# A change to a kernel

A Trainium2 kernel in raw Bass. Each change is traced through the code before it is run; then its result is given, and at the end why.

## The inputs

From the reference program:

~~~python
kernel_name = 'mk_xattn_ffn_d4_seqx_r8_81a8c9'
~~~

The reference program's inputs, by name, type and shape:

~~~text
x: float32 [8, 128, 512]
ctx_4096: float32 [8, 128, 512]
itok_BxS2_0_2047: int32 [8, 128]
mask_1x1xSxS2_ff0: float32 [1, 1, 128, 128]
L0_xattn_Wq: float32 [512, 512]
L0_xattn_Wk: float32 [512, 128]
L0_xattn_Wv: float32 [512, 128]
L0_xattn_Wo: float32 [512, 512]
L0_ffn_gate_t: int32 [1792, 512]
L0_ffn_up_t: int32 [1792, 512]
L0_ffn_down_t: int32 [512, 1792]
L0_ffn_gate_s: float32 [1792]
L0_ffn_up_s: float32 [1792]
L0_ffn_down_s: float32 [512]
L1_xattn_Wq: float32 [512, 4096]
L1_xattn_Wk: float32 [512, 1024]
L1_xattn_Wv: float32 [512, 1024]
L1_xattn_Wo: float32 [4096, 512]
L1_xattn_q_norm_w: float32 [128]
L1_xattn_k_norm_w: float32 [128]
L1_ffn_router_w: float32 [8, 512]
L1_ffn_router_b: float32 [8]
L1_ffn_A: float32 [8, 16, 512]
L1_ffn_Bm: float32 [8, 512, 16]
L2_xattn_Wq: float32 [512, 512]
L2_xattn_Wk: float32 [512, 128]
L2_xattn_Wv: float32 [512, 128]
L2_xattn_Wo: float32 [512, 512]
L2_ffn_W_gate: float32 [512, 8]
L2_ffn_b_gate: float32 [8]
L2_ffn_W_e: float32 [8, 512, 512]
L2_ffn_b_e: float32 [8, 512]
L3_xattn_q_proj_w: float32 [4096, 512]
L3_xattn_k_proj_w: float32 [1024, 512]
L3_xattn_v_proj_w: float32 [1024, 512]
L3_xattn_o_proj_w: float32 [512, 4096]
L3_xattn_q_norm_w: float32 [128]
L3_xattn_k_norm_w: float32 [128]
L3_ffn_base_w: float32 [512, 512]
L3_ffn_base_b: float32 [512]
L3_ffn_A: float32 [64, 512]
L3_ffn_B: float32 [16, 512, 64]
L3_ffn_router_w: float32 [16, 512]
~~~

## The kernel

This version passes the check below. Parts that the changes do not touch are left out, as marked.

~~~python
from contextlib import ExitStack
import numpy as np
import concourse.bass as bass
from concourse import mybir
F32 = mybir.dt.float32
F16 = mybir.dt.float16
BF16 = mybir.dt.bfloat16
I32 = mybir.dt.int32
U32 = mybir.dt.uint32
ALU = mybir.AluOpType
ACT = mybir.ActivationFunctionType
AXX = mybir.AxisListType.X
P = 128
B = 8
S = 128
T = B * S
D = 512
DC = D // P
G = 8
HPG = 4
ND = 16
FF = 1792
FC = FF // P
FP = FC // 2
# ... lines 25 to 30 stand in the diff
WOUT = HPG * D
NORM_EPS = 1e-5
LOG_EXP = "natural_log_exp_and_others"
ROPE_THETA = 10000.0
# ... lines 35 to 85 left out
ITEMS = weight_items()
NUMBER = {(name, i): k for k, (name, i, *_rest) in enumerate(ITEMS)}
# ... lines 88 to 108 left out
def ffn2_tile(r):
    return (r // B, r % B) if r < 6 * B else (6 + r % 2, (r - 6 * B) // 2)
# ... lines 111 to 117 left out
def wide_pieces(n, s):
# ... lines 119 to 127 left out
    if n == 1 and s in (UNITS - 1, UNITS):
        return [(NUMBER["w_ffn3b", 1], 2 * (s - UNITS + 1)), (NUMBER["w_ffn3b", 1], 2 * (s - UNITS + 1) + 1)]
    return []
DOWN_LATE = [(FP - 1) * B - 2, (FP - 1) * B - 1, FP * B - 4, FP * B - 3, FP * B - 2, FP * B - 1]
DOWN_BANK = [0, 1, 2, 3, 1, 2]
# ... lines 133 to 140 stand in the diff
    return sum(len(t) for t in LN_GROUPS[:n]) + g
def build(nc, ins, out):
    ctx = ExitStack()
    with ctx:
# ... lines 145 to 150 left out
        xnT_hi, xnT_lo = sb("xnT_hi", [DC, T], F16), sb("xnT_lo", [DC, T], F16)
        ctxT_hi, ctxT_lo = sb("ctxT_hi", [DC, T], F16), sb("ctxT_lo", [DC, T], F16)
        const = sb("const", [NCONST], F32)
        expert_b = sb("expert_b", [8, D], F32)
        wgate2 = sb("wgate2", [DC * 8], F32)
        wgate2_hi, wgate2_lo = sb("wgate2_hi", [DC * 8], F16), sb("wgate2_lo", [DC * 8], F16)
        pos = sb("pos", [B], I32)
        raw = sb("raw", [2, QKV], F32)
        wa_hi, wa_lo = sb("wa_hi", [2, QKV], F16), sb("wa_lo", [2, QKV], F16)
        wo_hi, wo_lo = sb("wo_hi", [2, WOUT], F16), sb("wo_lo", [2, WOUT], F16)
# ... lines 161 to 196 left out
        hid = sb("hid", [2, D], F32)
# ... lines 198 to 212 left out
        def p_ring(j):
            k = j % 4
            hi, lo = (pT_hi, pT_lo) if k < 2 else (qT_hi, qT_lo)
            return probs[:, k // 2, k % 2 * 512:(k % 2 + 1) * 512], hi[:, k % 2, :], lo[:, k % 2, :]
        on = masked
        silu = rope_ab
        xn_slot = [xn[:, 0, :], xn[:, 1, :], hid[:, 0, :], hid[:, 1, :]]
        flow_slot = [probs[:, k // 2, k % 2 * 512:(k % 2 + 1) * 512] for k in range(4)]
        hid_hi, hid_lo = (t[:, :, :].rearrange("p s (c t) -> p s c t", c=2) for t in (bd_hi, bd_lo))
        ytmp = xn
        logits = sb("logits", [B, 16], F32)
# ... lines 224 to 231 left out
        pick_a, pick_b, route = sb("pick_a", [B, 16], F32), sb("pick_b", [B, 16], F32), sb("route", [B, 16], F32)
# ... lines 233 to 237 left out
        def q_bank(p):
            return bank[S0 if p in (1, 3) else Q]
        def sum_bank(p):
            return bank[S1 if p < 3 else Y if p < 5 else O]
        def quad(q):
# ... lines 243 to 251 stand in the diff
            return bank[(S0, KV, PT0, PT1)[g % 4] if b == 0 else (S0, KV)[g % 2]]
        def o_bank(t):
            return bank[(S1, O, Y)[t % 3]]
        def halves16(q):
            return bank[q][:, :].bitcast(F16)
        def c(name):
            a, b = COLS[name]
            return const[:, a:b]
        ident = c("ident")
# ... lines 261 to 265 left out
        def split_to(k, p):
            hi, lo = (wa_hi, wa_lo) if ITEMS[k][3] == "qkv" else (wo_hi, wo_lo)
            return hi[:, ITEMS[k][4] % 2, piece_of(k, p)], lo[:, ITEMS[k][4] % 2, piece_of(k, p)]
        x_loaded = [sem(f"x_loaded{i}") for i in range(4)]
        const_loaded, expert_b_loaded, pos_loaded, wgate2_loaded = (
            sem(n) for n in ("const_loaded", "expert_b_loaded", "pos_loaded", "wgate2_loaded"))
# ... lines 272 to 274 left out
        ctx_hi_split, ctx_split, wgate2_split = sem("ctx_hi_split"), sem("ctx_split"), sem("wgate2_split")
# ... lines 276 to 278 left out
        ln_aggr, ln_est, ln_act, ln_newton, ln_shift, ln_norm, ln_T, ln_hi, ln_lo = (
            sem(n) for n in ("ln_aggr", "ln_est", "ln_act", "ln_newton", "ln_shift", "ln_norm", "ln_T", "ln_hi", "ln_lo"))
# ... lines 281 to 291 left out
        (nb_vhi, nb_qhi, nb_khi, nb_qst_a, nb_kst, nb_ohi, ng_exp) = (
            sem(n) for n in ("nb_vhi", "nb_qhi", "nb_khi", "nb_qst_a", "nb_kst", "nb_ohi", "ng_exp"))
# ... lines 294 to 300 left out
        f0_gu, f0_y, f0_silu, f0_hid, f0_split, down_scaled, f0_add = (
            sem("f0_" + n) for n in ("gu", "y", "silu", "hid", "split", "down_scaled", "add"))
        f0_split_hi = sem("f0_split_hi")
        rt_z, rt_copy, rt_step, rt_exp, rt_done = (sem("rt_" + n) for n in ("z", "copy", "step", "exp", "done"))
        mx_mixed, mx_T, mx_hi, mx_lo, mx_y, mx_add, base_b_added = (
            sem("mx_" + n) for n in ("mixed", "T", "hi", "lo", "y", "add", "base_b_added"))
        e_y, e_tmp, e_relu, e_add = (sem("e_" + n) for n in ("y", "tmp", "relu", "add"))
# ... lines 308 to 336 left out
        def _(pool):
# ... lines 338 to 376 left out
            def narrow(n, rope):
                if rope:
                    roped_q(0)
                    q_lo(0)
                    roped_k(0)
                    k_lo(0)
                for j in range(-G, UNITS):
                    b, g = divmod(j, G)
                    f, p = b + 1, b + 2
                    if rope and g == 0 and 1 <= f < B:
                        roped_k(f)
                    if j >= 0:
                        probs_lo(n, j)
                    if g == 6 and f < B:
                        max_lo(n, f)
                    if rope and g == 0 and 1 <= f < B:
                        k_lo(f)
                    if rope and g == 6 and p < B:
                        roped_q(p)
                    if rope and g == 7 and p < B:
                        q_lo(p)
# ... lines 398 to 402 left out
            for h in range(2):
                pool.wait_ge(ctx_hi_split, h + 1)
                pool.tensor_tensor(ctxT_lo[:, :, h * 512:(h + 1) * 512], ctx_raw[h].rearrange("p (c t) -> p c t", c=DC),
                                   ctxT_hi[:, :, h * 512:(h + 1) * 512], ALU.subtract).then_inc(ctx_split, 1)
# ... lines 407 to 411 left out
            pool.tensor_scalar(wgate2[:, :], wgate2[:, :], WSCALE, 1.0, ALU.mult, ALU.mult).then_inc(wgate2_split, 1)
            pool.wait_ge(wgate2_split, 1)
            pool.tensor_tensor(wgate2_lo[:, :], wgate2[:, :], wgate2_hi[:, :], ALU.subtract).then_inc(wgate2_split, 1)
# ... lines 415 to 421 left out
        def _(pe):
            def passes(dst, pairs, start=True, stop=True):
                n = 3 * len(pairs)
                k = 0
                for lh, ll, rh, rl in pairs:
                    for l, r in ((lh, rh), (lh, rl), (ll, rh)):
                        mm = pe.matmul(dst, l, r, start=start and k == 0, stop=stop and k == n - 1)
                        k += 1
                return mm
            def tok(b):
                return slice(b * S, (b + 1) * S)
# ... lines 433 to 442 stand in the diff
                        pe.wait_ge(ln_lo, n * B + b - 3)
                    for k in range(DC):
                        mm = pe.transpose(bank[4 + b % 4][:, k * P:(k + 1) * P], xn_slot[b % 4][:, k * P:(k + 1) * P], ident)
                    mm.then_inc(ln_T, 1)
                    if early:
# ... lines 448 to 461 stand in the diff
                wkh = wa_hi[:, slot_a, 2048:QKV].rearrange("p (c n) -> p c n", c=DC)
                wkl = wa_lo[:, slot_a, 2048:QKV].rearrange("p (c n) -> p c n", c=DC)
                def proj_q(b, half):
                    if half == 0:
                        pe.wait_ge(ln_lo, 2 * n * 2 * B + b + 1)
# ... lines 467 to 581 left out
                def early(b):
                    if b == 3:
                        weights("w_qkv" + name, 0)
                    if b in (3, 4):
                        proj_q(0, b - 3)
                    if b == 5 and n == 1:
                        proj_kv(0)
# ... lines 589 to 596 left out
                for j in range(-G, UNITS + 4):
# ... lines 598 to 620 left out
                    if g == 6 and 1 <= b < B:
                        out_proj(b - 1, 0)
                    if g == 7 and f < B:
# ... lines 624 to 654 stand in the diff
                    if r in DOWN_LATE[:2]:
                        pe.wait_ge(f0_hid, 4 * FP - 1)
                    elif r in DOWN_LATE[-2:]:
# ... lines 658 to 660 left out
                    mm = passes(down_bank(r)[:, :],
                                [(hid_hi[:, j % 2, ch, tok(b)], hid_lo[:, j % 2, ch, tok(b)],
                                  wo_hi[:, slot, ch * 512:(ch + 1) * 512],
                                  wo_lo[:, slot, ch * 512:(ch + 1) * 512]) for ch in range(2)])
                    mm.then_inc(f0_y, 1)
# ... lines 666 to 680 stand in the diff
                    if v % 4 == 3:
                        pe.wait_ge(f0_gu, v + 1)
                        pe.sem_inc(qkv_used, 1)
                last = FP - 1
# ... lines 685 to 697 left out
                pe.wait_ge(f0_gu, 4 * FP)
# ... lines 699 to 852 left out
            def router(n, ln, wh, wl, cols):
                def logits_of(b):
                    pe.wait_ge(ln_lo, ln * B + b + 1)
                    mm = passes(bank[b][:, 0:cols], [(xnT_hi[:, k, tok(b)], xnT_lo[:, k, tok(b)], wh[:, k, :], wl[:, k, :])
                                                     for k in range(DC)])
                    mm.then_inc(rt_z, 1)
                def early(b):
                    if b >= 4:
                        logits_of(b - 4)
                normed(ln, early)
                pe.wait_ge(ln_lo, (ln + 1) * B)
                for b in range(4, B):
                    logits_of(b)
# ... lines 866 to 873 left out
            def ffn1():
                slot = ITEMS[NUMBER["w_ffn1", 0]][4] % 2
# ... lines 876 to 880 left out
                for b in range(B):
# ... lines 882 to 885 left out
                        pe.wait_ge(mx_add, b - 1)
                    hi, lo = mixT(0, b)
                    passes(bank[2 + b % 2][:, :], [(hi, lo, wa_hi[:, slot, 544:1056],
# ... lines 889 to 912 stand in the diff
                        pe.sem_inc(qkv_used, 1)
                for b in range(B):
                    expert(48 + 2 * b)
# ... lines 916 to 919 left out
            def ffn3():
                slot = ITEMS[NUMBER["w_ffn3a", 0]][4] % 2
                zh = wa_hi[:, slot, 2048:2368].rearrange("p (c n) -> p c n", c=DC)
                zl = wa_lo[:, slot, 2048:2368].rearrange("p (c n) -> p c n", c=DC)
                def logits_of(b):
                    if b == 0:
                        weights("w_ffn3a", 0)
                    pe.wait_ge(ln_lo, 7 * B + b + 1)
                    mm = passes(quad(b // 4)[:, b % 4, 0:80], [(xnT_hi[:, k, tok(b)], xnT_lo[:, k, tok(b)], zh[:, k, :],
                                                                zl[:, k, :]) for k in range(DC)])
                    if b % 4 == 3:
                        mm.then_inc(rt_z, 1)
                def early(b):
                    if b >= 3:
                        logits_of(b - 3)
# ... lines 935 to 949 left out
                for b in range(B):
# ... lines 951 to 953 left out
                    hi, lo = mixT(1, b)
                    passes(bank[2 + b % 6][:, :], [(hi[:, k * P:(k + 1) * P], lo[:, k * P:(k + 1) * P],
                                                    low[k // 4][0][:, k % 4 * D:(k % 4 + 1) * D],
                                                    low[k // 4][1][:, k % 4 * D:(k % 4 + 1) * D])
                                                   for k in range(8)], start=False).then_inc(mx_y, 1)
                    if b in (1, 2):
# ... lines 960 to 970 stand in the diff
        @block.scalar
        def _(act):
            def high(k, p):
                name, index, n, kind, slot, scaled = ITEMS[k]
                if p == 0:
# ... lines 976 to 979 left out
                    if slot >= 2:
                        act.wait_ge(qkv_used if kind == "qkv" else out_used, slot - 1)
                src, scale = landed(k, p)
                act.activation(split_to(k, p)[0], src, ACT.Copy, scale=scale).then_inc(hi_split, 1)
            def inverse_roots(n, g):
                lo, hi = LN_GROUPS[n][g]
                act.wait_ge(ln_est, ln_link(n, g) + 1)
                act.activation(ln_log[:, lo:hi], ln_a[:, lo:hi], ACT.Ln).then_inc(ln_act, 1)
                act.wait_ge(ln_act, 2 * ln_link(n, g) + 1)
                act.activation(ln_r0[:, lo:hi], ln_log[:, lo:hi], ACT.Exp, scale=-0.5).then_inc(ln_act, 1)
# ... lines 990 to 996 stand in the diff
                for b in range(lo, hi):
                    if b >= 4:
                        act.wait_ge(ln_T, n * B + b - 3)
                    act.activation(flow_slot[b % 4], x[:, b, :], ACT.Identity, bias=ln_b[:, b:b + 1],
                                   scale=ln_r[:, b:b + 1]).then_inc(ln_norm, 1)
            def norm_root(n):
                inverse_roots(n, 0)
                for b in range(B):
                    if b == 2:
                        inverse_roots(n, 1)
                    tile_high(n, b)
            def ctx_high(h):
                act.wait_ge(ctx_loaded[h], 16)
                act.activation(ctxT_hi[:, :, h * 512:(h + 1) * 512], ctx_raw[h].rearrange("p (c t) -> p c t", c=DC),
                               ACT.Copy).then_inc(ctx_hi_split, 1)
            def narrow(n, rope):
                def q_part(b):
# ... lines 1014 to 1016 left out
                    if rope:
                        act.wait_ge(nb_qn, b + 1)
                        src, scale = qn[:, :], 1.0
                    else:
                        act.wait_ge(nb_projq, BB + 1)
                        src, scale = bank[Q][:, :], 0.25 * UNSCALE
                    for slot in (0, 2):
                        op = act.activation(q_part_slots[:, slot], src.rearrange("p (m c d) -> p m c d", m=2, d=ND), ACT.Copy,
                                            scale=scale)
                    op.then_inc(nb_qhi, 1)
                def k_part(b):
# ... lines 1028 to 1030 left out
                    if rope:
                        act.wait_ge(nb_kn, b + 1)
                        src, scale = kn[:, 0:P], 1.0
                    else:
                        src, scale = bank[KV][:, 0:P], UNSCALE
                    for slot in (0, 1):
                        op = act.activation(k_part_slots[:, slot], src.rearrange("p (m c d) -> p m c d", m=2, d=ND), ACT.Copy,
                                            scale=scale)
                    op.then_inc(nb_khi, 1)
                def v_part(b):
# ... lines 1041 to 1046 left out
                    act.activation(vn_hi[:, b % 4, :, 0:ND], bank[KV][:, P:2 * P].rearrange("p (g d) -> p g d", d=ND), ACT.Copy,
                                   scale=UNSCALE).then_inc(nb_vhi, 1)
# ... lines 1049 to 1054 left out
                def max_hi(b):
# ... lines 1056 to 1060 left out
                    act.activation(max_slots[:, 0], src, ACT.Copy).then_inc(nb_max_hi, 1)
                def soft(j):
# ... lines 1063 to 1067 left out
                    p32, hi, lo = p_ring(j)
                    act.activation(p32, bank[PT0 + j % 2][:, :], ACT.Exp)
                    act.activation(hi, bank[PT0 + j % 2][:, :], ACT.Exp).then_inc(ng_exp, 1)
                def out_hi(b):
# ... lines 1072 to 1074 left out
                    act.activation(oT_hi[:, :], o_bank(2 * b + 1)[:, :], ACT.Copy).then_inc(nb_ohi, 1)
# ... lines 1076 to 1078 left out
                for j in range(-G, UNITS + 4):
# ... lines 1080 to 1088 left out
                    if g == 6 and f < B:
                        max_hi(f)
                    if g == (4 if b < B else 3) and b >= 1:
# ... lines 1092 to 1108 stand in the diff
                inverse_roots(2, 0)
                for b in range(4):
                    tile_high(2, b)
            def wide(n, tiles):
                width = tiles * S
                nr = 4 + tiles
                def queries(p):
# ... lines 1116 to 1119 left out
                    act.activation(sq_hi, q_bank(p)[:, :], ACT.Square, scale=UNSCALE).then_inc(w_sqq, 1)
                    act.activation(qh_hi[:, p // 4 % 2, p % 4 * 512:(p % 4 + 1) * 512], q_bank(p)[:, :], ACT.Copy,
                                   scale=w_comb[:, n:n + 1]).then_inc(w_qhi, 1)
                def root(chain, lo, hi):
                    act.activation(rms_log[:, lo:hi], rms_a[:, lo:hi], ACT.Ln).then_inc(w_log, 1)
                    act.wait_ge(w_log, n * CHAINS + chain)
                    act.activation(rms_r0[:, lo:hi], rms_log[:, lo:hi], ACT.Exp, scale=-0.5).then_inc(w_rms0, 1)
# ... lines 1127 to 1162 left out
                def step(s):
# ... lines 1164 to 1193 left out
                    def roots():
                        if has_k or has_q:
                            if has_k:
                                act.wait_ge(w_meank, U + 2)
                            else:
                                act.wait_ge(w_meanq, U + 5)
                            lo, hi = 0 if has_q else 4, nr if has_k else 4
                            act.activation(rms_log[:, lo:hi], rms_a[:, lo:hi], ACT.Ln).then_inc(w_log, 1)
                            act.wait_ge(w_log, chain)
                            act.activation(rms_r0[:, lo:hi], rms_log[:, lo:hi], ACT.Exp, scale=-0.5).then_inc(w_rms0, 1)
                    def out_hi():
                        if 1 <= s <= UNITS:
# ... lines 1206 to 1208 left out
                            act.activation(oT_hi[:, :], bank[O][:, :], ACT.Copy).then_inc(w_ohi, 1)
# ... lines 1210 to 1221 left out
                    if has_k:
                        act.wait_ge(w_kT, U + 2)
                        act.activation(kT_hi[:, 0:width], bank[KV][:, 0:width], ACT.Copy).then_inc(w_khi, 1)
# ... lines 1225 to 1233 left out
                prologue()
                for s in range(UNITS + 1):
                    step(s)
# ... lines 1237 to 1243 stand in the diff
                    for b in range(B):
                        act.wait_ge(rt_done, n * B + b + 1)
                        act.activation(down[:, b, 0:low], bank[b][:, E:E + low], ACT.Copy, scale=0.5 * UNSCALE).then_inc(rt_copy, 1)
                if soft:
                    act.wait_ge(rt_step, soft)
                    act.activation(expl[:, :, 0:E], rprob[:, :, 0:E], ACT.Exp).then_inc(rt_exp, 1)
            def mix(n, chunks):
                for b in range(B):
# ... lines 1252 to 1259 left out
                    if n == 0 and b < PIECES:
                        high(NUMBER["w_qkv2", 0], b)
            def ffn2():
# ... lines 1263 to 1268 stand in the diff
                for r in range(64):
                    e, b = ffn2_tile(r)
                    relu(r)
# ... lines 1272 to 1289 left out
            inverse_roots(0, 1)
            ctx_high(0)
            for b in range(B):
# ... lines 1293 to 1299 stand in the diff
            router(0, 8, 128, 2)
# ... lines 1301 to 1307 stand in the diff
            router(2, 16, 64, 21)
            mix(1, 8)
        @block.vector
        def _(dve):
            def low(k, p):
                dve.wait_ge(hi_split, PIECES * k + p + 1)
                src, scale = landed(k, p)
                hi, lo = split_to(k, p)
# ... lines 1316 to 1333 left out
            def variances(n, g):
                lo, hi = LN_GROUPS[n][g]
                dve.wait_ge(ln_stats, n * B + hi)
                for b in range(lo, hi):
                    dve.bn_aggr(mv[:, b, :], stats[:, b, :]).then_inc(ln_aggr, 1)
                dve.wait_ge(ln_aggr, n * B + hi)
                dve.tensor_scalar(ln_a[:, lo:hi], mv[:, lo:hi, 1], NORM_EPS, None, ALU.add).then_inc(ln_est, 1)
            def roots(n, g):
                lo, hi = LN_GROUPS[n][g]
                link = ln_link(n, g)
                dve.wait_ge(ln_est, link + 1)
                dve.wait_ge(ln_act, 2 * link + 2)
                newton(ln_a[:, lo:hi], ln_r0[:, lo:hi], ln_t[:, lo:hi], ln_r[:, lo:hi], ln_newton, 3 * link)
                dve.wait_ge(ln_newton, 3 * link + 3)
            def flow_roots(n, g):
                lo, hi = LN_GROUPS[n][g]
# ... lines 1350 to 1352 left out
            def norm_tile(n, b):
                if b >= 4:
                    dve.wait_ge(ln_T, n * B + b - 3)
                slot = (flow_slot if n == 2 else xn_slot)[b % 4]
                dve.tensor_scalar(slot, x[:, b, :], mv[:, b, 0:1], ln_r[:, b:b + 1], ALU.subtract,
                                  ALU.mult).then_inc(ln_norm, 1)
            def first_tiles(n):
                roots(n, 0)
                for b in range(4):
# ... lines 1362 to 1368 stand in the diff
                if n % 2 == 0:
                    first_tiles(n)
                low_part(n, 0)
                low_part(n, 1)
                norm_tile(n, 4)
                norm_tile(n, 5)
                low_part(n, 2)
                roots(n, 1)
                low_part(n, 3)
                norm_tile(n, 6)
                norm_tile(n, 7)
                for b in range(4, B):
                    low_part(n, b)
# ... lines 1382 to 1410 left out
            def narrow(n, rope):
# ... lines 1412 to 1489 left out
                def normalise(b, half):
# ... lines 1491 to 1498 left out
                    dve.tensor_tensor(heads(on[:, half * 256:(half + 1) * 256], 16), o[:, :, 0:ND],
                                      inv_total_n[:, half, :].unsqueeze(2).broadcast_to([P, 16, ND]), ALU.mult).then_inc(nb_on, 1)
                def out_lo(b):
                    dve.wait_ge(nb_ohi, n * B + b + 1)
                    dve.tensor_tensor(oT_lo[:, :], o_bank(2 * b + 1)[:, :], oT_hi[:, :], ALU.subtract).then_inc(nb_olo, 1)
                def add(b):
                    BB = n * B + b
                    dve.wait_ge(nb_out, BB + 1)
                    dve.scalar_tensor_tensor(x[:, b, :], o_bank(2 * b + 1)[:, :], UNSCALE, x[:, b, :], ALU.mult,
                                             ALU.add).then_inc(nb_y, 1)
# ... lines 1509 to 1512 left out
                for j in range(-G, UNITS + 5):
# ... lines 1514 to 1529 left out
                    if g == 6 and p < B:
                        q_part(p)
                    if g == 7 and 0 <= b < B:
# ... lines 1533 to 1563 stand in the diff
                    if r >= B:
                        dve.wait_ge(f0_add, down_link(r - B) + 1)
                    dve.scalar_tensor_tensor(x[:, b, :], down_bank(r)[:, :], UNSCALE, x[:, b, :], ALU.mult,
                                             ALU.add).then_inc(f0_add, 1)
                def finish(b):
                    r = (FP - 1) * B + b
# ... lines 1570 to 1576 stand in the diff
                        scale_down(FP - 1)
                    if v < 4 * FP - 2:
                        for k, p in ffn0_pieces(v):
                            low(k, p)
# ... lines 1581 to 1752 left out
            def route_link(op):
                rt[0] += 1
                op.then_inc(rt_step, 1)
                dve.wait_ge(rt_step, rt[0])
# ... lines 1757 to 1766 stand in the diff
                        dve.scalar_tensor_tensor(logits[:, b, 0:E], bank[b][:, 0:E], UNSCALE, bias, ALU.mult,
                                                 ALU.add).then_inc(rt_done, 1)
                    dve.wait_ge(rt_done, (n + 1) * B)
# ... lines 1770 to 1803 left out
            def mix(n, E, R, scale):
# ... lines 1805 to 1817 left out
                def mixed_low(b):
                    dve.wait_ge(mx_hi, n * B + b + 1)
                    hi, lo = mixT(n, b)
# ... lines 1821 to 1825 left out
                def add(b):
# ... lines 1827 to 1830 left out
                    dve.scalar_tensor_tensor(x[:, b, :], y, scale, x[:, b, :], ALU.mult, ALU.add).then_inc(mx_add, 1)
                blend(0)
                blend(1)
                for b in range(B + 1):
# ... lines 1835 to 1843 left out
                        tile_stats(b - 2, mx_add, b - 1)
                    if b == FIRST + 1 and n == 0:
                        variances(4, 0)
# ... lines 1847 to 1861 stand in the diff
                    if e >= 1:
                        dve.wait_ge(e_add, q if e == 7 else q - B + 1)
# ... lines 1864 to 1870 stand in the diff
                        tile_stats(b - 1, e_add, r)
                        if b % 2 == 0:
                            variances(6, b // 2 - 1)
# ... lines 1874 to 1910 left out
            dve.wait_ge(w_comb_ready, 2)
            dve.memset(ones16[:, :], 1.0)
            for m in range(2):
# ... lines 1914 to 1920 stand in the diff
            layer_norm(3)
            router(0, 8, c("router1_b"), 128, 1, 0.0)
# ... lines 1923 to 1929 stand in the diff
            layer_norm(7)
            router(2, 16, None, 64, 2, 1e-6)
            mix(1, 16, 64, UNSCALE)
# ... lines 1933 to 1994 left out
~~~

## The check

Each version is built for the chip and then run in the instruction-level simulator with its race detector on. The run must end, and the outputs must be finite and agree with the reference within bounds. A version can fail by a data race, a semaphore race, a deadlock, NaN or inf, wrong values, a read of memory that it has not written, or a refusal by the build. The simulator fills memory that was never written with NaN and refuses most reads of bytes that still belong to an earlier tile.

## Change 1, to the kernel above

~~~diff
--- before.py
+++ after.py
@@ -25,6 +25,7 @@
 UNITS = B * G
 FIRST = 6
 CHAINS = UNITS + 4
+ROUTED2 = 19
 WSCALE = 64.0
 UNSCALE = 1.0 / WSCALE
 QKV = DC * (HPG * P) + DC * 2 * P
@@ -133,8 +134,8 @@
 def down_link(r):
     first = (FP - 1) * B
     return r if r < first - 2 or r >= first + 4 else r + 4 if r < first else r - 2
-LN_GROUPS = [[(0, FIRST), (FIRST, B)]] * 2 + [[(0, 4), (4, 8)]] + [[(0, FIRST), (FIRST, B)]] * 3 + \
-            [[(0, 2), (2, 4), (4, 6), (6, 8)]] + [[(0, FIRST), (FIRST, B)]]
+LN_GROUPS = [[(0, FIRST), (FIRST, B)], [(0, 4), (4, 6), (6, 7), (7, 8)], [(0, 4), (4, 8)]] + [[(0, FIRST), (FIRST, B)]] * 2 + \
+            [[(0, 4), (4, 6), (6, 7), (7, 8)]] + [[(0, 2), (2, 4), (4, 6), (6, 8)]] + [[(0, FIRST), (FIRST, B)]]
 def flow_link(n, g):
     return 0 if n == 2 else 1 + g
 def ln_link(n, g):
@@ -243,9 +244,11 @@
             return bank[q][:, :].rearrange("p (b c) -> p b c", b=4)
         bank = [ctx.enter_context(nc.psum_tensor(f"bank{i}", [P, 512], F32)) for i in range(8)]
         Q, KV, S0, S1, PT0, PT1, O, Y = range(8)
+        def ln_bank(n, b):
+            return bank[(Q, KV, S0)[b % 3] if n in (1, 5) and b < 6 else 4 + b % 4]
         def gate_unit(v):
             j, ch, hf = v // 4, v // 2 % 2, v % 2
-            return (j, hf, ch) if j == FP - 1 else (j, ch, hf)
+            return (j, hf, ch) if j in (0, FP - 1) else (j, ch, hf)
         def down_bank(r):
             return bank[DOWN_BANK[DOWN_LATE.index(r)] if r in DOWN_LATE else 4 + r % 4]
         def s_bank(b, g):
@@ -433,10 +436,6 @@
             def normed(n, early=None):
                 for b in range(B):
                     pe.wait_ge(ln_norm, n * B + b + 1)
-                    if b == 2 and n in (1, 5):
-                        pe.wait_ge(nb_y, (n // 4 + 1) * B - 1)
-                    if b == 3 and n in (1, 5):
-                        pe.wait_ge(nb_on, 2 * (n // 4 + 1) * B - 1)
                     if b == 3 and n in (3, 7):
                         pe.wait_ge(w_y, (n // 4 + 1) * UNITS)
                     if b >= 4:
@@ -448,14 +447,18 @@
                         early(b)
             def turn_tile(n, b):
                 pe.wait_ge(ln_norm, n * B + b + 1)
-                if b >= 4:
+                if n in (1, 5):
+                    if 3 <= b < 6:
+                        pe.wait_ge(ln_lo, n * B + b - 2)
+                elif b >= 4:
                     pe.wait_ge(ln_lo, n * B + b - 3)
+                slot = (xn_slot if n in (1, 5) else flow_slot)[b % 4]
                 for k in range(DC):
-                    mm = pe.transpose(bank[4 + b % 4][:, k * P:(k + 1) * P], flow_slot[b % 4][:, k * P:(k + 1) * P], ident)
+                    mm = pe.transpose(ln_bank(n, b)[:, k * P:(k + 1) * P], slot[:, k * P:(k + 1) * P], ident)
                 mm.then_inc(ln_T, 1)
             def weights(name, i):
                 pe.wait_ge(split_done, NUMBER[name, i] + 1)
-            def narrow(n, name):
+            def narrow(n, name, filler):
                 slot_a, slot_o = ITEMS[NUMBER["w_qkv" + name, 0]][4] % 2, ITEMS[NUMBER["w_out" + name, 0]][4] % 2
                 wqh = wa_hi[:, slot_a, 0:2048].rearrange("p (c n) -> p c n", c=DC)
                 wql = wa_lo[:, slot_a, 0:2048].rearrange("p (c n) -> p c n", c=DC)
@@ -624,31 +627,43 @@
                         turn_max(f)
                     if g == 7 and p < B:
                         proj_kv(p)
+                    if b == B - 1 and g >= 3:
+                        turn_tile(4 * n + 1, g - 3)
+                    if b == B and g < 3:
+                        filler(g)
                     if g == 3 and b == B:
                         out_proj(b - 1, 0)
                         out_proj(b - 1, 1)
+            def gate_up(v, parts=(0, 1)):
+                j, ch, hf = gate_unit(v)
+                slot = ITEMS[NUMBER["w_ffn0", j]][4] % 2
+                if v % 4 == 0 and parts[0] == 0:
+                    weights("w_ffn0", j)
+                if v >= 2:
+                    pe.wait_ge(f0_hid, v - 1)
+                for part in parts:
+                    a = part * 1024 + ch * 512
+                    mm = passes(bank[2 * (v % 2) + part][:, :],
+                                [(wa_hi[:, slot, a + k * P:a + (k + 1) * P], wa_lo[:, slot, a + k * P:a + (k + 1) * P],
+                                  xnT_hi[:, k, hf * 512:(hf + 1) * 512], xnT_lo[:, k, hf * 512:(hf + 1) * 512])
+                                 for k in range(DC)])
+                if parts[-1] == 1:
+                    mm.then_inc(f0_gu, 1)
+            def ffn0_filler(k):
+                if k == 0:
+                    turn_tile(1, 5)
+                    pe.wait_ge(ln_lo, B + 5)
+                    gate_up(0, (0,))
+                if k == 2:
+                    turn_tile(1, 6)
+                    gate_up(0, (1,))
             def ffn0():
-                def gate_up(v, parts=(0, 1)):
-                    j, ch, hf = gate_unit(v)
-                    slot = ITEMS[NUMBER["w_ffn0", j]][4] % 2
-                    if v % 4 == 0 and parts[0] == 0:
-                        weights("w_ffn0", j)
-                    if v >= 2:
-                        pe.wait_ge(f0_hid, v - 1)
-                    for part in parts:
-                        a = part * 1024 + ch * 512
-                        mm = passes(bank[2 * (v % 2) + part][:, :],
-                                    [(wa_hi[:, slot, a + k * P:a + (k + 1) * P], wa_lo[:, slot, a + k * P:a + (k + 1) * P],
-                                      xnT_hi[:, k, hf * 512:(hf + 1) * 512], xnT_lo[:, k, hf * 512:(hf + 1) * 512])
-                                     for k in range(DC)])
-                    if parts[-1] == 1:
-                        mm.then_inc(f0_gu, 1)
                 def down_proj(j, b):
                     slot = ITEMS[NUMBER["w_ffn0d", j]][4] % 2
                     r = j * B + b
                     if b == 0:
                         weights("w_ffn0d", j)
-                    if j == FP - 1:
+                    if j in (0, FP - 1):
                         pe.wait_ge(f0_split, 4 * j + 2 + 2 * (b // 4))
                     elif b % 4 == 0:
                         pe.wait_ge(f0_split, 4 * j + 3 + b // 4)
@@ -666,15 +681,15 @@
                     if b == B - 1 and j < FP - 1:
                         pe.wait_ge(f0_y, down_link(r) + 1)
                         pe.sem_inc(out_used, 1)
-                def early(b):
-                    if b >= 6:
-                        pe.wait_ge(ln_lo, B + 4)
-                        gate_up(0, (b - 6,))
-                normed(1, early)
-                pe.wait_ge(ln_lo, 2 * B)
-                for v in range(4 * FP - 1):
-                    if v >= 1:
-                        gate_up(v)
+                pe.wait_ge(ln_lo, B + 6)
+                pe.wait_ge(nb_y, B)
+                gate_up(1, (0,))
+                turn_tile(1, 7)
+                gate_up(1, (1,))
+                for v in range(2, 4 * FP - 1):
+                    if v == 2:
+                        pe.wait_ge(ln_lo, 2 * B)
+                    gate_up(v)
                     if v >= 4:
                         down_proj(v // 4 - 1, 2 * (v % 4))
                         down_proj(v // 4 - 1, 2 * (v % 4) + 1)
@@ -889,24 +904,50 @@
                                                     wa_lo[:, slot, 544:1056])]).then_inc(mx_y, 1)
                 pe.wait_ge(mx_y, B)
                 pe.sem_inc(qkv_used, 1)
+            def expert(r):
+                e, b = ffn2_tile(r)
+                slot = ITEMS[NUMBER["w_ffn2", e]][4] % 2
+                hi, lo = (wo_hi, wo_lo) if e == 7 else (wa_hi, wa_lo)
+                wh = hi[:, slot, 0:2048].rearrange("p (c n) -> p c n", c=DC)
+                wl = lo[:, slot, 0:2048].rearrange("p (c n) -> p c n", c=DC)
+                if b == 0:
+                    weights("w_ffn2", e)
+                if r >= 4:
+                    pe.wait_ge(e_tmp, r - 3)
+                passes(bank[r % 4][:, :], [(xnT_hi[:, k, tok(b)], xnT_lo[:, k, tok(b)], wh[:, k, :], wl[:, k, :])
+                                           for k in range(DC)]).then_inc(e_y, 1)
+            def ffn2_filler(k):
+                if k == 0:
+                    turn_tile(5, 5)
+                    pe.wait_ge(ln_lo, 5 * B + 4)
+                    expert(0)
+                if k == 1:
+                    pe.wait_ge(wgate2_split, 2)
+                    pe.wait_ge(ng_exp, 2 * UNITS)
+                    for b in range(3):
+                        gate_logits(b)
+                if k == 2:
+                    turn_tile(5, 6)
+                    pe.wait_ge(ln_lo, 5 * B + 6)
+                    for b in range(3, 6):
+                        gate_logits(b)
+            def gate_logits(b):
+                wh = wgate2_hi[:, :].rearrange("p (c n) -> p c n", c=DC)
+                wl = wgate2_lo[:, :].rearrange("p (c n) -> p c n", c=DC)
+                mm = passes(quad(PT0)[:, b % 4, 8 * (b // 4):8 * (b // 4) + 8],
+                            [(xnT_hi[:, k, tok(b)], xnT_lo[:, k, tok(b)], wh[:, k, :], wl[:, k, :]) for k in range(DC)])
+                if b == B - 1:
+                    mm.then_inc(rt_z, 1)
             def ffn2():
-                pe.wait_ge(wgate2_split, 2)
-                router(1, 5, wgate2_hi[:, :].rearrange("p (c n) -> p c n", c=DC),
-                       wgate2_lo[:, :].rearrange("p (c n) -> p c n", c=DC), 8)
-                pe.wait_ge(rt_done, 2 * B)
-                def expert(r):
-                    e, b = ffn2_tile(r)
-                    slot = ITEMS[NUMBER["w_ffn2", e]][4] % 2
-                    hi, lo = (wo_hi, wo_lo) if e == 7 else (wa_hi, wa_lo)
-                    wh = hi[:, slot, 0:2048].rearrange("p (c n) -> p c n", c=DC)
-                    wl = lo[:, slot, 0:2048].rearrange("p (c n) -> p c n", c=DC)
-                    if b == 0:
-                        weights("w_ffn2", e)
-                    if r >= 4:
-                        pe.wait_ge(e_tmp, r - 3)
-                    passes(bank[r % 4][:, :], [(xnT_hi[:, k, tok(b)], xnT_lo[:, k, tok(b)], wh[:, k, :], wl[:, k, :])
-                                               for k in range(DC)]).then_inc(e_y, 1)
-                for r in range(48):
+                expert(1)
+                turn_tile(5, 7)
+                expert(2)
+                pe.wait_ge(ln_lo, 6 * B)
+                gate_logits(6)
+                gate_logits(7)
+                pe.wait_ge(nb_y, 2 * B)
+                expert(3)
+                for r in range(4, 48):
                     expert(r)
                     if r % B == B - 1:
                         pe.wait_ge(e_y, r + 1)
@@ -960,11 +1001,11 @@
                         pe.wait_ge(mx_add, B + b)
                         base(b + 5)
             pe.wait_ge(const_loaded, 16)
-            narrow(0, "0")
+            narrow(0, "0", ffn0_filler)
             ffn0()
             wide(0, 2, "1", 2)
             ffn1()
-            narrow(1, "2")
+            narrow(1, "2", ffn2_filler)
             ffn2()
             wide(1, 6, "3", 1)
             ffn3()
@@ -990,7 +1031,7 @@
             def tile_high(n, b):
                 act.wait_ge(ln_T, n * B + b + 1)
                 act.activation(xnT_hi[:, :, b * S:(b + 1) * S],
-                               bank[4 + b % 4][:, :].rearrange("p (c t) -> p c t", c=DC), ACT.Copy).then_inc(ln_hi, 1)
+                               ln_bank(n, b)[:, :].rearrange("p (c t) -> p c t", c=DC), ACT.Copy).then_inc(ln_hi, 1)
             def flow_norm(n, g):
                 lo, hi = LN_GROUPS[n][g]
                 act.wait_ge(ln_shift, flow_link(n, g) + 1)
@@ -1092,17 +1133,38 @@
                         out_hi(b - 1)
                     if g == (7 if rope else 6) and p < B:
                         q_part(p)
+                    ln = 4 * n + 1
+                    if b == B - 1:
+                        if g == 1:
+                            inverse_roots(ln, 0)
+                        if g >= 3:
+                            tile_high(ln, g - 3)
+                        if g == 4:
+                            inverse_roots(ln, 1)
+                    if b == B and g == 0:
+                        tile_high(ln, 5)
+                    if b == B and g == 1:
+                        inverse_roots(ln, 2)
                     for k, pc in narrow_pieces(n, j):
                         high(k, pc)
+                if n == 0:
+                    gate(0)
+                    act.preload_act_table_set(LOG_EXP)
+                tile_high(ln, 6)
+                inverse_roots(ln, 3)
+                tile_high(ln, 7)
+            def gate(v):
+                j, ch, hf = gate_unit(v)
+                act.wait_ge(f0_gu, v + 1)
+                if v >= 2:
+                    act.wait_ge(f0_hid, v - 1)
+                cc = 2 * j + ch
+                act.activation(silu[:, v % 2, :], bank[2 * (v % 2)][:, :], ACT.Silu,
+                               scale=c("gate_s")[:, cc:cc + 1]).then_inc(f0_silu, 1)
             def ffn0():
                 for v in range(4 * FP):
-                    j, ch, hf = gate_unit(v)
-                    act.wait_ge(f0_gu, v + 1)
-                    if v >= 2:
-                        act.wait_ge(f0_hid, v - 1)
-                    cc = 2 * j + ch
-                    act.activation(silu[:, v % 2, :], bank[2 * (v % 2)][:, :], ACT.Silu,
-                                   scale=c("gate_s")[:, cc:cc + 1]).then_inc(f0_silu, 1)
+                    if v:
+                        gate(v)
                     for k, p in ffn0_pieces(v):
                         high(k, p)
                 act.preload_act_table_set(LOG_EXP)
@@ -1237,7 +1299,7 @@
             def router(n, E, low, soft):
                 if n == 2:
                     for q in range(2):
-                        act.wait_ge(rt_done, 2 * B + q + 1)
+                        act.wait_ge(rt_done, B + q + 2)
                         act.activation(down[:, 4 * q:4 * q + 4, 0:low], quad(q)[:, :, E:E + low], ACT.Copy,
                                        scale=0.5 * UNSCALE).then_inc(rt_copy, 1)
                 elif low:
@@ -1263,6 +1325,8 @@
                 def relu(r):
                     e, b = ffn2_tile(r)
                     act.wait_ge(e_tmp, r + 1)
+                    if r == 0:
+                        act.wait_ge(rt_step, ROUTED2)
                     if r >= 2:
                         act.wait_ge(e_add, r - 1)
                     act.activation(hid[:, r % 2, :], ytmp[:, r % 2, :], ACT.Relu, scale=route[:, b, e:e + 1]).then_inc(e_relu, 1)
@@ -1293,7 +1357,6 @@
                 tile_high(0, b)
             ctx_high(1)
             narrow(0, True)
-            norm_root(1)
             ffn0()
             wide(0, 2)
             norm_root(3)
@@ -1301,7 +1364,6 @@
             mix(0, 1)
             norm_root(4)
             narrow(1, False)
-            norm_root(5)
             ffn2()
             wide(1, 1)
             norm_root(7)
@@ -1362,7 +1424,7 @@
                     norm_tile(n, b)
             def low_part(n, b):
                 dve.wait_ge(ln_hi, n * B + b + 1)
-                dve.tensor_tensor(xnT_lo[:, :, b * S:(b + 1) * S], bank[4 + b % 4][:, :].rearrange("p (c t) -> p c t", c=DC),
+                dve.tensor_tensor(xnT_lo[:, :, b * S:(b + 1) * S], ln_bank(n, b)[:, :].rearrange("p (c t) -> p c t", c=DC),
                                   xnT_hi[:, :, b * S:(b + 1) * S], ALU.subtract).then_inc(ln_lo, 1)
             def layer_norm(n):
                 variances(n, 1)
@@ -1533,31 +1595,59 @@
                         normalise(b, 0)
                     if g == 7 and f < B:
                         spread_max(f)
-                    if j == UNITS + 2:
-                        variances(4 * n + 1, 0)
-                        first_tiles(4 * n + 1)
+                    ln = 4 * n + 1
+                    if b == B - 1:
+                        if g == 0:
+                            variances(ln, 0)
+                        if g == 1:
+                            roots(ln, 0)
+                            norm_tile(ln, 0)
+                            variances(ln, 1)
+                        if 2 <= g <= 4:
+                            norm_tile(ln, g - 1)
+                        if g == 5:
+                            roots(ln, 1)
+                        if g in (5, 6):
+                            norm_tile(ln, g - 1)
+                        if g >= 3:
+                            low_part(ln, g - 3)
+                    if b == B and g == 0:
+                        low_part(ln, 5)
+                    if b == B and g == 1:
+                        variances(ln, 2)
+                        roots(ln, 2)
+                        norm_tile(ln, 6)
+                    if b == B and g == 3:
+                        low_part(ln, 6)
+                        if n == 0:
+                            hidden(0)
                     if g == 4 and b == B:
                         add(b - 1)
                     for k, pc in narrow_pieces(n, j - 1):
                         low(k, pc)
-                dve.wait_ge(nb_y, (n + 1) * B)
+                variances(ln, 3)
+                roots(ln, 3)
+                norm_tile(ln, 7)
+                low_part(ln, 7)
+            def hidden(v):
+                j, ch, hf = gate_unit(v)
+                cc = 2 * j + ch
+                dve.wait_ge(f0_silu, v + 1)
+                if v == 0:
+                    dve.wait_ge(ln_T, B + 7)
+                if v >= 2:
+                    dve.wait_ge(f0_split, v - 1)
+                dve.scalar_tensor_tensor(hid[:, v % 2, :], bank[2 * (v % 2) + 1][:, :], c("up_s")[:, cc:cc + 1],
+                                         silu[:, v % 2, :], ALU.mult, ALU.mult).then_inc(f0_hid, 1)
+                dve.wait_ge(f0_hid, v + 1)
+                if j >= 2:
+                    dve.wait_ge(f0_y, (j - 1) * B)
+                where = slice(hf * 512, (hf + 1) * 512)
+                dve.tensor_copy(hid_hi[:, j % 2, ch, where], hid[:, v % 2, :]).then_inc(f0_split_hi, 1)
+                dve.wait_ge(f0_split_hi, v + 1)
+                dve.tensor_tensor(hid_lo[:, j % 2, ch, where], hid[:, v % 2, :], hid_hi[:, j % 2, ch, where],
+                                  ALU.subtract).then_inc(f0_split, 1)
             def ffn0():
-                def hidden(v):
-                    j, ch, hf = gate_unit(v)
-                    cc = 2 * j + ch
-                    dve.wait_ge(f0_silu, v + 1)
-                    if v >= 2:
-                        dve.wait_ge(f0_split, v - 1)
-                    dve.scalar_tensor_tensor(hid[:, v % 2, :], bank[2 * (v % 2) + 1][:, :], c("up_s")[:, cc:cc + 1],
-                                             silu[:, v % 2, :], ALU.mult, ALU.mult).then_inc(f0_hid, 1)
-                    dve.wait_ge(f0_hid, v + 1)
-                    if j >= 2:
-                        dve.wait_ge(f0_y, (j - 1) * B)
-                    where = slice(hf * 512, (hf + 1) * 512)
-                    dve.tensor_copy(hid_hi[:, j % 2, ch, where], hid[:, v % 2, :]).then_inc(f0_split_hi, 1)
-                    dve.wait_ge(f0_split_hi, v + 1)
-                    dve.tensor_tensor(hid_lo[:, j % 2, ch, where], hid[:, v % 2, :], hid_hi[:, j % 2, ch, where],
-                                      ALU.subtract).then_inc(f0_split, 1)
                 def add(r):
                     b = r % B
                     dve.wait_ge(f0_y, down_link(r) + 1)
@@ -1570,7 +1660,8 @@
                     add(r)
                     tile_stats(b, f0_add, down_link(r) + 1)
                 for v in range(4 * FP - 1):
-                    hidden(v)
+                    if v:
+                        hidden(v)
                     if v % 4 == 1 and v < 4 * FP - 4:
                         scale_down(v // 4)
                     if v == 4 * FP - 4:
@@ -1757,10 +1848,17 @@
             def router(n, E, bias, low, soft, eps):
                 if n == 2:
                     for q in range(2):
-                        dve.wait_ge(rt_z, 2 * B + q + 1)
+                        dve.wait_ge(rt_z, B + q + 2)
                         dve.tensor_scalar(logits[:, 4 * q:4 * q + 4, 0:E], quad(q)[:, :, 0:E], UNSCALE, None,
                                           ALU.mult).then_inc(rt_done, 1)
-                    dve.wait_ge(rt_done, 2 * B + 2)
+                    dve.wait_ge(rt_done, B + 3)
+                elif n == 1:
+                    dve.wait_ge(rt_z, B + 1)
+                    for q in range(2):
+                        op = dve.scalar_tensor_tensor(logits[:, 4 * q:4 * q + 4, 0:E], quad(PT0)[:, :, 8 * q:8 * q + 8], UNSCALE,
+                                                      bias.unsqueeze(1).broadcast_to([P, 4, E]), ALU.mult, ALU.add)
+                    op.then_inc(rt_done, 1)
+                    dve.wait_ge(rt_done, B + 1)
                 else:
                     for b in range(B):
                         dve.wait_ge(rt_z, n * B + b + 1)
@@ -1847,15 +1945,14 @@
                 if n == 0:
                     tile_stats(B - 1, mx_add, B)
                 dve.wait_ge(mx_add, (n + 1) * B)
+            def bias(r):
+                e, b = ffn2_tile(r)
+                dve.wait_ge(e_y, r + 1)
+                if r >= 2:
+                    dve.wait_ge(e_relu, r - 1)
+                dve.scalar_tensor_tensor(ytmp[:, r % 2, :], bank[r % 4][:, :], UNSCALE, expert_b[:, e, :], ALU.mult,
+                                         ALU.add).then_inc(e_tmp, 1)
             def ffn2():
-                dve.wait_ge(expert_b_loaded, 16)
-                def bias(r):
-                    e, b = ffn2_tile(r)
-                    dve.wait_ge(e_y, r + 1)
-                    if r >= 2:
-                        dve.wait_ge(e_relu, r - 1)
-                    dve.scalar_tensor_tensor(ytmp[:, r % 2, :], bank[r % 4][:, :], UNSCALE, expert_b[:, e, :], ALU.mult,
-                                             ALU.add).then_inc(e_tmp, 1)
                 def add(q):
                     e, b = ffn2_tile(q)
                     dve.wait_ge(e_relu, q + 1)
@@ -1864,7 +1961,8 @@
                     dve.tensor_tensor(x[:, b, :], x[:, b, :], hid[:, q % 2, :], ALU.add).then_inc(e_add, 1)
                 for r in range(64):
                     e, b = ffn2_tile(r)
-                    bias(r)
+                    if r >= 2:
+                        bias(r)
                     if r >= 1:
                         add(r - 1)
                     if e == 6 and b >= 1:
@@ -1914,7 +2012,6 @@
                 dve.tensor_scalar(w_comb[:, m:m + 1], w_comb[:, m:m + 1], float(np.float32(1 / np.sqrt(P))), None,
                                   ALU.mult).then_inc(w_comb_ready, 1)
             narrow(0, True)
-            layer_norm(1)
             ffn0()
             dve.wait_ge(w_comb_ready, 4)
             wide(0, 2, 1e-6)
@@ -1923,7 +2020,9 @@
             mix(0, 8, 16, UNSCALE)
             layer_norm(4)
             narrow(1, False)
-            layer_norm(5)
+            dve.wait_ge(expert_b_loaded, 16)
+            bias(0)
+            bias(1)
             router(1, 8, c("router2_b"), 0, 0, 0.0)
             ffn2()
             wide(1, 1, 1e-5)
~~~

### Trace

1. The diff in order:
- `ROUTED2 = 19`, a wait value on `rt_step`.
- `LN_GROUPS` for norms 1 and 5 become (0,4), (4,6), (6,7), (7,8), which moves `ln_link`.
- `ln_bank` puts tiles 0..5 of norms 1 and 5 in Q, KV, S0 (banks 0, 1, 2) and tiles 6, 7 in banks 6, 7. `gate_unit` orders j = 0 by half first.
- PE `normed` loses two waits, `turn_tile` serves norms 1 and 5, and `narrow` takes fillers.
- PE `gate_up` moves out of `ffn0`, `down_proj` changes its `f0_split` waits, and the ffn0 head changes.
- PE `expert`, `gate_logits` and the ffn2 head; router 1 has one `rt_z` increment.
- ACT and DVE norm work moves into `narrow`, with `gate(0)` and `hidden(0)`.
- `rt_done` and `rt_z` counts change. `bias(0)` and `bias(1)` precede router 1, and `relu(0)` waits for `ROUTED2`.

2. Link counts. Each group adds one to `ln_est`, two to `ln_act` and three to `ln_newton`. Norm 0 has 2 groups, so norm 1 has links 2, 3, 4, 5 and norm 2 starts at 6. ACT issues `inverse_roots` 0, 1, 2, 3 in that order, and DVE issues `variances` and `roots` in the same order. Every `ln_link` wait comes from the same table, so the chain stays exact. `ln_aggr` waits for n*B+hi after increments over lo..hi: 12, 14, 15, 16 for norm 1. Exact.

3. Are Q, KV and S0 free during block b = 7? `s_bank` returns KV and S0 for later blocks. The printed loop runs a block ahead (`f = b + 1`, `p = b + 2`), with `turn_max(f)` and `spread_max(f)` only for f < B. The exact score lines are left out; the printed structure puts block 7's maxima in iteration b = 6. The first `turn_tile` (b = 7, g = 3) waits on `ln_norm`, whose DVE producer follows those reads on its queue.

4. Reuse of the three banks. Tile 3 writes Q after `ln_lo >= n*B+1`, tile 4 writes KV after +2, tile 5 writes S0 after +3. Each low follows its high through `ln_hi`, so both readers are finished. Tile 6 goes to bank 6 (O): `o_bank(13)` is O, read by `add(6)` before `variances(ln, 2)` can have its stats. Tile 7 goes to Y, which is `o_bank(14)`; its norm follows the block 7 normalisation and add. Closed.

5. Slots. `norm_tile(4)` to `norm_tile(7)` wait for `ln_T` n*B+1..+4, so each of the four slots is transposed before reuse. The aliases of `hid` inside `narrow` are in lines left out, so an earlier user cannot be settled there. `xnT` tiles are overwritten from b = 7, g = 3, while the last `proj_q` has p = 7 at b = 5.

6. Cycle search in block 7. DVE g = 0 forms variance group 0. ACT g = 1 takes its roots, DVE g = 1 finishes them and writes tile 0. PE g = 3 transposes it, ACT g = 3 copies, DVE g = 3 subtracts. Middle: DVE g = 5 `roots(ln, 1)` needs ACT g = 4, which needs tile 1, normalised at DVE g = 2. PE g = 6 tile 3 needs low 0 from DVE g = 3. Last: PE g = 7 tile 4 needs DVE g = 5. No wait points forwards.

7. Cycle search in the tail. PE `filler(0)` needs norm 5 (DVE g = 6), then `ln_lo` B+5, produced by DVE g = 7. PE `filler(2)` needs `norm_tile(6)` from DVE at UNITS+1, whose ACT roots are at UNITS+1. DVE at UNITS+3 waits `ln_hi` of tile 6. ACT issues that after `gate(0)`, which needs only `filler(2)`. `hidden(0)` then needs that same `gate(0)`. `add(7)` precedes `variances(ln, 3)`; ACT reaches its roots after `tile_high(ln, 6)`. PE waits `nb_y >= B` before `turn_tile(1, 7)`, but after `out_proj(7)`. This finds no cycle. The `narrow_pieces` schedule is left out, so the timing of the weights wait at UNITS remains unseen.

8. ffn0 operands. v = 0 is (ch 0, hf 0) and v = 1 is (ch 1, hf 0), so both read tiles 0..3. v = 2 reads tiles 4..7 after `ln_lo >= 2B`. Bank 0 is rewritten after `ln_lo` B+5 (tile 3 read), bank 1 after the same wait (tile 4), bank 2 after B+6 (tile 5), bank 3 after `nb_y >= B`; `o_bank(15)` is S1. All are covered.

9. Does `hidden(0)` overwrite tile 6, still being transposed in `hid[:, 0, :]`? The line `dve.wait_ge(ln_T, B + 7)` closes it. `hid[:, 1, :]` at v = 1 follows `low_part(ln, 7)`, hence transpose 7. `hid_hi` aliases `bd_hi`, whose PE readers precede `gate_up(0)`'s increment in PE order; the Trainium skill states that matmuls complete in program order.

10. `down_proj(0, b)` waits `f0_split` 2 for b < 4 and 4 for the rest. With half-first order, units 0, 1 cover both chunks of tiles 0..3 and units 2, 3 the rest. Middle j = 1 keeps 7 and 8, and last j = 6 keeps 26 and 28. Correct.

11. Router 1. `gate_logits(b)` writes columns 8*(b//4) onward of quarter b%4 in bank 4, after `ng_exp >= 2*UNITS`. Eight groups share a bank with `start=True` each. The Trainium skill's PSUM page says the start clears bits and not data, and no two groups are open together, so the values survive. DVE reads the quarters with columns 0:8 and 8:16 and a broadcast bias of [P,4,8], which matches.

12. Counts. `rt_z` is 8 after router 0, 9 after router 1, then 10 and 11: the waits are B+1 and B+q+2. `rt_done` is 8, 9, 10, 11, with waits B+1, B+q+2 and B+3. Is 19 right? ACT's third router waits `rt_step` 21 where the first waits 2, so 19 links precede it. `relu(0)` at 19 therefore follows router 1's links; the final write of `route` is in left-out lines.

13. ffn2 order. Experts 0, 1, 2 use banks 0, 1, 2 after `ln_lo` 5B+4, then 5B+6, and expert 3 uses bank 3 after `nb_y >= 2B`. Expert 4 waits `e_tmp >= 1` from `bias(0)`. `bias(0)` and `bias(1)` write `xn` slots 0, 1; their `e_y` waits follow the transposes of tiles 4, 5 in PE order. Router 1's `rt_z` wait needs `gate_logits(7)`, issued before expert 3 and free of `bias(2)`. `relu(0)` writes `hid` after ACT's own `tile_high(5, 7)`. Does `expert_b` get read early? Its load wait stands before `bias(0)`. Closed.

14. Names: `gate`, `hidden`, `bias` and `gate_logits` are all defined before their first call at run time, and `ln` is bound on every loop trip. Engines and memories of the operands are unchanged in kind.

15. No fault follows from the printed lines. The riskiest new access is `hidden(0)` writing `hid[:, 0, :]` beside tile 6's transpose, closed by `dve.wait_ge(ln_T, B + 7)`. The residual risk is in unprinted aliases of `hid` and in the piece schedule. The forecast is a pass.

Verdict before the run: it passes the check (chance of passing: 77 in 100).

### Result

The version passed the check.

## Why change 1 passed

A near version failed with a data race:

~~~text
RaceCondition: Single-core race (core 0)
WRITE(route) without proper synchronization with prior op READ(route) which is Activation instruction #1697, but this WRITE is only synchronized with Activation instructions through #1696.
Prior Instruction I-21920 : ACT Activation wait:S[e_tmp]>=1 out=[dt.float32@hid_set:[[1024, 128], [1, 512]]] in=[dt.float32@xn_set:[[1024, 128], [1, 512]], 0, dt.float32@route_set:[[128, 128], [1, 1]], 0] func=ActivationFunctionType.Relu  update:S[e_relu]++1
[cut]
~~~

From that version to this one (the hunks that bear on the fault; 8 others are left out):

~~~diff
--- before.py
+++ after.py
@@ -26,4 +26,5 @@
 FIRST = 6
 CHAINS = UNITS + 4
+ROUTED2 = 19
 WSCALE = 64.0
 UNSCALE = 1.0 / WSCALE
@@ -1306,4 +1326,6 @@
                     e, b = ffn2_tile(r)
                     act.wait_ge(e_tmp, r + 1)
+                    if r == 0:
+                        act.wait_ge(rt_step, ROUTED2)
                     if r >= 2:
                         act.wait_ge(e_add, r - 1)
~~~

The change puts `bias(0)` and `bias(1)` before `router(1, 8, c("router2_b"), 0, 0, 0.0)` on the Vector queue. `bias(0)` increments `e_tmp` while router 1 has yet to write `route`. Scalar's `relu(0)` waits for `e_tmp` and then reads `scale=route[:, b, e:e + 1]`, so `e_tmp` no longer shows that the routing weights are final.

The line that keeps it right is `act.wait_ge(rt_step, ROUTED2)` at `r == 0`, with `ROUTED2 = 19`. Later `relu` calls follow it on the same Scalar queue.

The near version lacks both lines. Its message names a WRITE of `route` not synchronized with the Activation read in I-21920, whose only wait is `S[e_tmp]>=1` and whose inputs are `xn_set` and `route_set`: that is `relu(0)`. The message does not name the writing instruction; it is likely one of router 1's.

In the kernel before the change, `bias(0)` stood inside `ffn2()`, after the router on the same queue, so `e_tmp >= 1` came behind the routing chain.

The rule, from the code and the message: a wait for a semaphore count that is reached before a producer runs cannot order a reader of that producer's output. That 19 covers the last write of `route` rests on router lines left out, supported by the pass.

The trace in hindsight. The forecast was right. Step 12 decided it: ACT's third router waits 21 and its first waits 2, which gives 19 links ahead, so `relu(0)` follows router 1. Step 13 looked at the early `bias` calls for `e_y`, `xn` and `hid`, and step 12 alone closed `route`. Step 15 chose `hidden(0)` as the riskiest access; the near run shows that the `route` read was a risk as well. Steps 3, 5, 7 and 12 rested partly on left-out lines: the score reads, the aliases of `hid`, the piece schedule and the last write of `route`. The pass settles these for the simulator only; a chip run is not run.

To carry over. When an instruction that raises a semaphore is moved ahead of another producer on its queue, check every consumer that waits on that semaphore for operands it had been getting from the overtaken producer.
